# A change to a kernel

A Trainium2 kernel in Tile for eight cores. Each change is traced through the code before it is run; then its result is given, and at the end why.

## The inputs

From the reference program:

~~~python
kernel_name = 'mk_sandwich_d1_jaxref_r8_d90a60'
_drawn_inputs = setup_float32
def setup_float32(seed: int=0):
    np.random.seed(seed)
    _w = jnp.asarray
    def _L0_attn_setup():
        import jax, jax.numpy as jnp
        import numpy as np
        B, S, D = (2, 256, 128)
        H, P = (16, 64)
        NUM_OUT = 128
        key = jax.random.key(0)
        ks = jax.random.split(key, 9)
        sc = 0.05
        return {'x': jax.random.normal(ks[0], (B, S, D), jnp.float32), 'q_w': jax.random.normal(ks[1], (H, P, D), jnp.float32) * sc, 'q_b': jax.random.normal(ks[2], (H, 1, P), jnp.float32) * sc, 'k_w': jax.random.normal(ks[3], (H, P, D), jnp.float32) * sc, 'k_b': jax.random.normal(ks[4], (H, 1, P), jnp.float32) * sc, 'v_w': jax.random.normal(ks[5], (H, P, D), jnp.float32) * sc, 'v_b': jax.random.normal(ks[6], (H, 1, P), jnp.float32) * sc, 'l_w': jax.random.normal(ks[7], (NUM_OUT, P * H), jnp.float32) * sc, 'l_b': jax.random.normal(ks[8], (1, NUM_OUT), jnp.float32) * sc}
    _L0_attn_in = _L0_attn_setup()
    def _L0_ffn_setup():
        import jax, jax.numpy as jnp
        import numpy as np
        B, S, D, FF, E, L = (8, 256, 128, 512, 16, 4)
        def _unipool_layer(xt, router, W1, W2):
            logits = xt @ router
            probs = jax.nn.softmax(logits, axis=-1)
            w = jnp.max(probs, axis=-1)
            idx = jnp.argmax(probs, axis=-1)
            def body(acc, params):
                w1, w2, i = params
                h = jax.nn.silu(xt @ w1) @ w2
                sel = jnp.where(idx == i, w, 0.0)
                return (acc + sel[:, None] * h, None)
            out, _ = jax.lax.scan(body, jnp.zeros_like(xt), (W1, W2, jnp.arange(W1.shape[0])))
            return out
        key = jax.random.key(0)
        k0, k1, k2, k3 = jax.random.split(key, 4)
        x = jax.random.normal(k0, (B, S, D), dtype=jnp.float32)
        routers = jax.random.normal(k1, (L, D, E), dtype=jnp.float32) * 0.02
        W1 = jax.random.normal(k2, (E, D, FF), dtype=jnp.float32) * 0.02
        W2 = jax.random.normal(k3, (E, FF, D), dtype=jnp.float32) * 0.02
        return {'x': x, 'routers': routers, 'W1': W1, 'W2': W2}
    _L0_ffn_in = _L0_ffn_setup()
    _d = {'L0_attn_x': _L0_attn_in['x'], 'L0_attn_q_w': _L0_attn_in['q_w'], 'L0_attn_q_b': _L0_attn_in['q_b'], 'L0_attn_k_w': _L0_attn_in['k_w'], 'L0_attn_k_b': _L0_attn_in['k_b'], 'L0_attn_v_w': _L0_attn_in['v_w'], 'L0_attn_v_b': _L0_attn_in['v_b'], 'L0_attn_l_w': _L0_attn_in['l_w'], 'L0_attn_l_b': _L0_attn_in['l_b'], 'L0_ffn_routers': _L0_ffn_in['routers'], 'L0_ffn_W1': _L0_ffn_in['W1'], 'L0_ffn_W2': _L0_ffn_in['W2']}
    _x0 = _d['L0_attn_x']
    _d['L0_attn_x'] = jax.random.normal(jax.random.fold_in(jax.random.key(0), 1), (4, 512, 128), dtype=_x0.dtype)
    del _x0
    return _d
def setup_float32(seed=0):
    import zlib
    import numpy as np
    out = dict(_drawn_inputs(seed))
    spreads = {}
    factors = {'L0_attn_q_b': 8.0,
     'L0_attn_k_b': 3.369,
     'L0_ffn_routers': 8.0,
     'L0_ffn_W1': 8.0,
     'L0_ffn_W2': 8.0}
    for name, (base, spread) in spreads.items():
        noise = np.random.default_rng([zlib.crc32(name.encode()), seed]).standard_normal(out[name].shape)
        drawn = base * np.exp(spread * noise) if base else spread * noise
        out[name] = jnp.asarray(drawn.astype(out[name].dtype))
    for name, factor in factors.items():
        out[name] = (out[name] * factor).astype(out[name].dtype)
    return out
def setup_inputs():
    return {k: jnp.asarray(v).astype(jnp.bfloat16) for k, v in setup_float32(0).items()}
~~~

## The kernel

This version passes the check below.

~~~python
from concourse import bass, mybir
from concourse.libnrt import (
    PhysicalAddress,
    get_dma_mask_from_physical,
    logical_to_physical_core_id,
)
from concourse.kernels.custom_comms.operand import DstId, remote_transfer
from concourse.masks import make_identity
F32 = mybir.dt.float32
F32R = mybir.dt.float32r
BF = mybir.dt.bfloat16
F16 = mybir.dt.float16
I32 = mybir.dt.int32
A = mybir.ActivationFunctionType
ALU = mybir.AluOpType
X = mybir.AxisListType.X
PSUM = bass.MemoryType.PSUM
def input_shard_spec():
    return {
        "L0_attn_x": (("core_a", "core_b"), None, None),
        "L0_attn_q_w": ("hbm", None, None),
        "L0_attn_k_w": ("hbm", None, None),
        "L0_attn_v_w": ("hbm", None, None),
        "L0_attn_q_b": ("hbm", None, None),
        "L0_attn_k_b": ("hbm", None, None),
        "L0_attn_v_b": ("hbm", None, None),
        "L0_attn_l_w": (None, "hbm"),
    }
C = 32
def ln_stats(nc, pool, x, n, mhalf, tag, nmr=False):
    st = pool.tile([128, n, 6], F32, name=f"st{tag}")
    mv = pool.tile([128, n, 2], F32, name=f"mv{tag}")
    rs = pool.tile([128, n], F32, name=f"rs{tag}")
    for i in range(n):
        nc.vector.bn_stats(out=st[:, i, :], in_=x[:, i, :])
    for i in range(n):
        nc.vector.bn_aggr(out=mv[:, i, :], in_=st[:, i, :])
    nc.vector.tensor_scalar(out=rs[:], in0=mv[:, :, 1], scalar1=1e-5, scalar2=None, op0=ALU.add)
    nc.gpsimd.tensor_tensor(out=rs[:], in0=rs[:], in1=mhalf[:, 0:n], op=ALU.pow)
    nm = None
    if nmr:
        nm = pool.tile([128, n], F32, name=f"nm{tag}")
        nc.vector.scalar_tensor_tensor(out=nm[:], in0=mv[:, :, 0], scalar=-1.0, in1=rs[:], op0=ALU.mult, op1=ALU.mult)
    return mv, rs, nm
def ln_center(nc, pool, x, n, mhalf, tag, w=None):
    st = pool.tile([128, n, 6], F32, name=f"st{tag}")
    mv = pool.tile([128, n, 2], F32, name=f"mv{tag}")
    rs = pool.tile([128, n], F32, name=f"rs{tag}")
    xm = pool.tile([128, n, 128], F32, name=f"xm{tag}")
    for i in range(n):
        nc.vector.bn_stats(out=st[:, i, :], in_=x[:, i, :])
    for i in range(n):
        nc.vector.bn_aggr(out=mv[:, i, :], in_=st[:, i, :])
    if w is None:
        nc.vector.tensor_scalar(out=rs[:], in0=mv[:, :, 1], scalar1=1e-5, scalar2=None, op0=ALU.add)
    else:
        nc.vector.tensor_tensor(out=rs[:], in0=mv[:, :, 1], in1=w[:], op=ALU.mult)
        nc.vector.tensor_tensor(out=rs[:], in0=rs[:], in1=w[:], op=ALU.mult)
        nc.vector.tensor_scalar(out=rs[:], in0=rs[:], scalar1=1e-5, scalar2=None, op0=ALU.add)
    nc.gpsimd.tensor_tensor(out=rs[:], in0=rs[:], in1=mhalf[:, 0:n], op=ALU.pow)
    for i in range(n):
        nc.vector.tensor_scalar(out=xm[:, i, :], in0=x[:, i, :], scalar1=mv[:, i, 0:1], scalar2=w[:, i : i + 1] if w is not None else None,
                                op0=ALU.subtract, **({"op1": ALU.mult} if w is not None else {}))
    return xm, rs
def transfers_to(arm, dst_rank, n_engines):
    base = arm.logical - arm.logical % 8
    pd = logical_to_physical_core_id(base + dst_rank, arm.node_id_4 & 1, trn_type="TRN2")
    ps = arm.pa.phys
    free = get_dma_mask_from_physical(ps, pd)
    mine = [e for e in range(16) if free >> e & 1][:n_engines]
    assert len(mine) == n_engines
    pa = PhysicalAddress.from_phys(pd)
    return [DstId(rid=pa.rid, pnc=pa.pnc)], sum(1 << e for e in mine)
def kernel(tc, ins, outs):
    nc = tc.nc
    x_in = ins["L0_attn_x"]
    out = outs[0]
    with tc.sbuf_pool(name="per", bufs=1) as per, tc.manual_schedule():
        xb = per.tile([128, 4, 128], BF, name="xb")
        nc.sync.dma_start(out=xb[:].rearrange("p (h j) d -> p h j d", h=2),
                          in_=x_in[:, :, :].rearrange("b (h p j) d -> p (b h) j d", h=2, p=128))
        wq = per.tile([128, 4, 128], BF, name="wq")
        wk = per.tile([128, 4, 128], BF, name="wk")
        wv = per.tile([128, 4, 128], BF, name="wv")
        for eng, w, n in ((nc.scalar, wq, "q"), (nc.scalar, wk, "k"), (nc.sync, wv, "v")):
            eng.dma_start(out=w[:], in_=ins[f"L0_attn_{n}_w"][:, :, :].rearrange("h p d -> (h p) d").rearrange("(t p) d -> p t d", p=128))
        mhalf = per.tile([128, 4], F32, name="mhalf")
        nc.vector.memset(mhalf[:], -0.5)
        idf = per.tile([128, 128], F32, name="idf")
        make_identity(nc, idf[:])
        idb = per.tile([128, 128], BF, name="idb")
        nc.vector.tensor_copy(idb[:], idf[:])
        b8 = per.tile([8, 128], BF, name="b8")
        nc.gpsimd.dma_start(out=b8[0:4, :], in_=ins["L0_attn_k_b"][:, :, :].rearrange("(t h) o p -> t (h o p)", h=2))
        nc.gpsimd.dma_start(out=b8[4:8, :], in_=ins["L0_attn_v_b"][:, :, :].rearrange("(t h) o p -> t (h o p)", h=2))
        lw = per.tile([128, 512], BF, name="lw")
        nc.sync.dma_start(out=lw[:], in_=ins["L0_attn_l_w"][:, :])
        lb = per.tile([128, 1], BF, name="lb")
        nc.sync.dma_start(out=lb[:], in_=ins["L0_attn_l_b"][:, :].rearrange("o d -> d o"))
        wr = per.tile([128, 4, 16], BF, name="wr")
        nc.sync.dma_start(out=wr[:], in_=ins["L0_ffn_routers"][:, :, :].rearrange("l d e -> d l e"))
        W = per.tile([128, 16, 1024], BF, name="W")
        for i in range(4):
            e = slice(4 * i, 4 * i + 4)
            nc.sync.dma_start(out=W[:, e, 0:512], in_=ins["L0_ffn_W1"][e, :, :].rearrange("e d f -> d e f"))
            for c in range(4):
                nc.sync.dma_start(out=W[:, e, 512 + c * 128 : 640 + c * 128], in_=ins["L0_ffn_W2"][e, c * 128 : c * 128 + 128, :].rearrange("e p d -> p e d"))
        po = per.tile([128, 512], F32, name="po")
        with tc.sbuf_pool(name="att", bufs=1) as at, \
                tc.tile_pool(name="ps", bufs=1, space=PSUM) as pp:
            def ps_s():
                return pp.tile([128, 512], F32, name="s", tag="s", bufs=4)
            def ps_m(dt=F32):
                return pp.tile([128, 512], dt, name="m", tag="m", bufs=3)
            pso = pp.tile([128, 512], F32, name="pso", tag="o")
            warm = ps_s()
            for _ in range(22):
                nc.tensor.matmul(warm[:, 0:128], idb[:], idb[:], start=True, stop=True)
            cst = {}
            consts = moe_consts(tc, nc, per, idf, cst)
            def some_consts(n):
                for _ in range(n):
                    next(consts, None)
            some_consts(5)
            mv, rs = [], []
            for i in (0, 2):
                m, r, _ = ln_stats(nc, at, xb[:, i : i + 2, :], 2, mhalf, f"a{i}")
                mv += [m[:, 0, :], m[:, 1, :]]
                rs += [r[:, 0:1], r[:, 1:2]]
            nmr = at.tile([128, 1], F32, name="nmr")
            some_consts(7)
            def fill(n):
                for _ in range(n):
                    nc.tensor.matmul(warm[:, 0:128], idb[:], idb[:], start=True, stop=True)
            xn = at.tile([128, 4, 128], F32, name="xn")
            def normalize():
                for i in range(3):
                    if i == 2:
                        nc.vector.scalar_tensor_tensor(out=nmr[:], in0=mv[3][:, 0:1], scalar=-1.0, in1=rs[3], op0=ALU.mult, op1=ALU.mult)
                    nc.vector.tensor_scalar(out=xn[:, i, :], in0=xb[:, i, :], scalar1=mv[i][:, 0:1], scalar2=rs[i], op0=ALU.subtract, op1=ALU.mult)
                nc.scalar.activation(out=xn[:, 3, :], in_=xb[:, 3, :], func=A.Identity, scale=rs[3], bias=nmr[:])
            wT = {}
            for n, w in (("q", wq), ("k", wk)):
                pt = ps_m(BF)
                for t in range(4):
                    nc.tensor.transpose(pt[:, t * 128 : (t + 1) * 128], w[:, t, :], idb[:])
                wT[n] = at.tile([128, 512], BF, name=f"wT{n}")
                if n == "k":
                    normalize()
                nc.scalar.copy(wT[n][:], pt[:])
                fill(6)
            ptb = pp.tile([128, 8], BF, name="ptb", tag="m", bufs=3)
            nc.tensor.transpose(ptb[:], b8[:], idb[0:8, 0:8])
            bT = at.tile([128, 8], F32, name="bT")
            nc.scalar.copy(bT[:], ptb[:])
            lwT = at.tile([128, 4, 128], BF, name="lwT")
            px = [ps_s(), ps_s()]
            for t in range(4):
                nc.tensor.transpose(px[t // 2][:, (t % 2) * 128 : (t % 2) * 128 + 128], xn[:, t, :], idf[:])
            plw = pp.tile([128, 512], BF, name="lwp", tag="s", bufs=4)
            for t in range(4):
                nc.tensor.transpose(plw[:, t * 128 : (t + 1) * 128], lw[:, t * 128 : (t + 1) * 128], idb[:])
            fill(5)
            xh = at.tile([128, 512], BF, name="xh")
            xl = at.tile([128, 512], F16, name="xl")
            for i in range(2):
                nc.scalar.copy(xh[:, 256 * i : 256 * i + 256], px[i][:, 0:256])
            mh = at.tile([128, 1024], BF, name="mh")
            ml = at.tile([128, 1024], F16, name="ml")
            bvr = at.tile([128, 4, 128], BF, name="bvr")
            bias = at.tile([128, 8, 128], F32, name="bias")
            v = at.tile([128, 4, 8, 128], F32, name="v")
            ps = {}
            hi, lo, nm, z, rz, es, vs = {}, {}, {}, {}, {}, {}, {}
            def by_parity(m, j):
                return m[:].rearrange("d (p j o) -> d p j o", p=4, j=2)[:, :, j, :]
            def do_lwT():
                nc.scalar.copy(lwT[:].rearrange("p t o -> p (t o)"), plw[:])
            def do_xl():
                for i in range(2):
                    c = slice(256 * i, 256 * i + 256)
                    nc.vector.tensor_tensor(out=xl[:, c], in0=px[i][:, 0:256], in1=xh[:, c], op=ALU.subtract)
            def do_bvr():
                nc.gpsimd.tensor_copy(bvr[:], bT[:, 4:8].unsqueeze(2).to_broadcast([128, 4, 128]))
            def do_pm(n, p):
                pq = ps[n, p] = ps_m()
                c = slice(p * 128, p * 128 + 128)
                nc.tensor.matmul(pq[:], wT[n][:, c], xh[:], start=True, stop=False)
                nc.tensor.matmul(pq[:], wT[n][:, c], xl[:], start=False, stop=True)
            def do_hi(n, p):
                t = hi[n, p] = at.tile([128, 512], BF, name=f"hi{n}{p}")
                if n == "q":
                    nc.scalar.activation(out=t[:], in_=ps[n, p][:], func=A.Copy, scale=0.125)
                else:
                    nc.scalar.activation(out=t[:], in_=ps[n, p][:], func=A.Identity, bias=bT[:, p : p + 1])
            def do_lo(n, p):
                t = lo[n, p] = at.tile([128, 512], F16, name=f"lo{n}{p}")
                scalar, op = (0.125, ALU.mult) if n == "q" else (bT[:, p : p + 1], ALU.add)
                nc.vector.scalar_tensor_tensor(out=t[:], in0=ps.pop((n, p))[:], scalar=scalar, in1=hi[n, p][:], op0=op, op1=ALU.subtract)
            def do_M():
                ps["M", 0], ps["M", 1] = ps_s(), ps_s()
                for h in range(8):
                    k = slice((h % 2) * 64, (h % 2) * 64 + 64)
                    nc.tensor.matmul(ps["M", h % 2][:, (h // 2) * 128 : (h // 2) * 128 + 128], wv[k, h // 2, :], lwT[k, h // 2, :],
                                     start=True, stop=True, skip_group_check=True)
            def do_mh(j):
                nc.scalar.copy(by_parity(mh, j), ps["M", j][:].rearrange("d (p o) -> d p o", p=4))
            def do_ml(j):
                nc.vector.tensor_tensor(out=by_parity(ml, j), in0=ps.pop(("M", j))[:].rearrange("d (p o) -> d p o", p=4), in1=by_parity(mh, j), op=ALU.subtract)
            def do_B(j):
                pb = ps["B", j] = ps_m()
                for p in range(4):
                    nc.tensor.matmul(pb[:, p * 128 : p * 128 + 128], bvr[64 * j : 64 * j + 64, p, :], lwT[64 * j : 64 * j + 64, p, :],
                                     start=True, stop=True, skip_group_check=True)
            def do_bi(j):
                nc.scalar.copy(bias[:].rearrange("k (p j) o -> k p j o", j=2)[:, :, j, :], ps.pop(("B", j))[:].rearrange("k (p o) -> k p o", p=4))
            def do_vm(j, kt):
                pv = ps["v", j, kt] = ps_m()
                c = slice(j * 512, j * 512 + 512)
                k = slice(kt * 128, kt * 128 + 128)
                nc.tensor.matmul(pv[:], xh[:, k], mh[:, c], start=True, stop=False)
                nc.tensor.matmul(pv[:], xl[:, k], mh[:, c], start=False, stop=False)
                nc.tensor.matmul(pv[:], xh[:, k], ml[:, c], start=False, stop=True)
            def do_ve(j, kt):
                nc.vector.tensor_tensor(out=v[:, kt, 4 * j : 4 * j + 4, :].rearrange("p h o -> p (h o)"), in0=ps.pop(("v", j, kt))[:],
                                        in1=bias[:, 4 * j : 4 * j + 4, :].rearrange("p h o -> p (h o)"), op=ALU.add)
            def do_s(g):
                p, kt = divmod(g, 4)
                kc = slice(kt * 128, kt * 128 + 128)
                ss = ps["s", g] = ps_s(), ps_s()
                for i, (kk, qq) in enumerate(((hi, hi), (hi, lo), (lo, hi))):
                    for s, o in zip(ss, (0, 64)):
                        nc.tensor.matmul(s[:], kk["k", p][o : o + 64, kc], qq["q", p][o : o + 64, :], start=(i == 0), stop=(i == 2))
                nm[g] = at.tile([128, 2], F32, name=f"nm{g}")
                z[g] = at.tile([128, 2], F32, name=f"z{g}")
                es[g] = at.tile([128, 2, 512], F32R, name=f"e{g}")
            def do_r(g, i):
                nc.vector.tensor_reduce(out=nm[g][:, i : i + 1], in_=ps["s", g][i][:], op=ALU.max, axis=X, negate=True)
            def do_e(g, i):
                nc.scalar.activation(out=es[g][:, i, :], in_=ps["s", g][i][:], func=A.Exp, bias=nm[g][:, i : i + 1], accum_out=z[g][:, i : i + 1])
            def do_z(g):
                rz[g] = at.tile([128, 2], F32, name=f"rz{g}")
                nc.vector.reciprocal(rz[g][:], z[g][:])
            def do_w(g):
                p, kt = divmod(g, 4)
                vs[g] = at.tile([128, 2, 128], F32R, name=f"vs{g}")
                nc.gpsimd.tensor_tensor(out=vs[g][:], in0=v[:, kt, 2 * p : 2 * p + 2, :],
                                        in1=rz[g][:].unsqueeze(2).to_broadcast([128, 2, 128]), op=ALU.mult)
                some_consts(2)
            attended = []
            def do_a(g):
                for i in range(2):
                    nc.tensor.matmul(pso[:], vs[g][:, i, :], es[g][:, i, :], start=(not attended and i == 0), stop=(len(attended) == 15 and i == 1))
                attended.append(g)
            order = (
                "lwT bvr xl pmq0 pmk0 hiq0 M hik0 loq0 pmq1 mh1 lok0 B0 mh0 ml1 B1 hiq1 s0 ml0 bi1 bi0 loq1 s1 r00 vm01 r01 e00 pmk1 r11 "
                "e01 vm02 ve01 e11 z0 s2 r10 hik1 ve02 e10 pmq3 lok1 s3 hiq3 r20 z1 vm03 r21 w1 e20 r31 e21 pmq2 ve03 a1 e31 s4 z2 r30 w2 "
                "hiq2 loq3 e30 a2 r40 s6 r41 e40 loq2 e41 vm00 r60 s5 r61 e60 z4 ve00 pmk3 e61 r51 w0 vm10 hik3 r50 s7 e51 w4 lok3 e50 a0 "
                "z6 r71 w6 s13 z5 r70 e71 w5 a6 z3 r130 e70 a4 w3 r131 e130 s15 z7 ve10 w7 e131 vm11 r151 z13 s12 r150 e151 ve11 e150 "
                "pmk2 r120 w13 s14 hik2 r121 e120 a3 lok2 e121 vm13 r140 r141 s11 e140 ve13 e141 a7 r111 s10 r110 e111 z12 vm12 z15 w15 "
                "r100 e110 r101 s8 e100 w12 z11 z14 ve12 e101 a15 w11 r80 s9 z10 w14 r81 e80 a11 r91 e81 w10 a14 r90 e91 a12 z8 w8 a10 "
                "e90 a13 z9 w9 a8 a5 a9 "
            )
            calls = {"lwT": do_lwT, "xl": do_xl, "bvr": do_bvr, "M": do_M}
            for n in "qk":
                for p in range(4):
                    for f, name in ((do_pm, "pm"), (do_hi, "hi"), (do_lo, "lo")):
                        calls[f"{name}{n}{p}"] = (f, n, p)
            for j in range(2):
                for f, name in ((do_mh, "mh"), (do_ml, "ml"), (do_B, "B"), (do_bi, "bi")):
                    calls[f"{name}{j}"] = (f, j)
                for kt in range(4):
                    calls[f"vm{j}{kt}"] = (do_vm, j, kt)
                    calls[f"ve{j}{kt}"] = (do_ve, j, kt)
            for g in range(16):
                for f, name in ((do_s, "s"), (do_z, "z"), (do_w, "w"), (do_a, "a")):
                    calls[f"{name}{g}"] = (f, g)
                for i in range(2):
                    calls[f"r{g}{i}"] = (do_r, g, i)
                    calls[f"e{g}{i}"] = (do_e, g, i)
            for name in order.split():
                f = calls.pop(name)
                f() if callable(f) else f[0](*f[1:])
            assert not calls
            some_consts(99)
            nc.scalar.copy(po[:], pso[:])
            odd = nc.vector.partition_id() % 2
            act = per.tile([128, 1], F32, name="act")
            nc.scalar.activation(out=act[:], in_=mhalf[:, 0:1], func=A.Silu)
        ra = per.tile([128, 256], F32, name="ra")
        with tc.collective(replica_groups=[list(range(8))], shared_outs=[ra[:]], sems=2) as cc:
            passed = cc.remote_sem_update_broadcast(cc.sems[1]).ins
            for arm in tc.SwitchCoreId([mybir.EngineType.Pool], n=512):
                rank = arm.logical % 8
                h = rank & 1
                ids, mask = transfers_to(arm, rank ^ 1, 16)
                cc.remote_dma_fused([remote_transfer(dst_ids=ids, dma_engine_mask=mask, remote_sem=cc.sems[0].sem,
                                                     src=po[:, 256 * (1 - h) : 256 * (1 - h) + 256], dst=ra[:])])
            cc.wait_inc(cc.sems[0], 16, acquire=[ra[:]])
            cc.wait_inc(cc.sems[1], passed.remote_sem_inc(), acquire=[ra[:]])
        x1 = per.tile([128, 2, 128], F32, name="x1")
        xt = per.tile([128, 2, 128], F32, name="xt0")
        with tc.tile_pool(name="px", bufs=1, space=PSUM) as pp:
            att = pp.tile([128, 2, 128], F32, name="att")
            wpx = pp.tile([128, 128], F32, name="wpx")
            def fill(n):
                for _ in range(n):
                    nc.tensor.matmul(wpx[:], idb[:], idb[:], start=True, stop=True)
            fill(28)
            oT = per.tile([128, 256], F32, name="oT")
            nc.vector.scalar_tensor_tensor(out=oT[:], in0=ra[:], scalar=lb[:], in1=po[:, bass.ds(odd * 256, 256)], op0=ALU.add, op1=ALU.add)
            for t in range(2):
                nc.tensor.transpose(att[:, t, :], oT[:, t * 128 : t * 128 + 128], idf[:])
            fill(62)
            xm, rs = ln_center(nc, per, att[:], 2, mhalf, "b")
            for i in range(2):
                nc.vector.scalar_tensor_tensor(out=x1[:, i, :], in0=xm[:, i, :], scalar=rs[:, i : i + 1], in1=xb[:, bass.ds(odd * 2 + i, 1), :].rearrange("p a d -> p (a d)"), op0=ALU.mult, op1=ALU.add)
            xm, rs = ln_center(nc, per, x1[:], 2, mhalf, "c")
            for i in range(2):
                nc.vector.tensor_scalar(out=xt[:, i, :], in0=xm[:, i, :], scalar1=rs[:, i : i + 1], scalar2=None, op0=ALU.mult)
        yb = per.tile([128, 2, 128], BF, name="yb")
        def finish(px, w):
            xm, rs = ln_center(nc, per, px, 2, mhalf, "d", w)
            for i in range(2):
                nc.vector.scalar_tensor_tensor(out=yb[:, i, :], in0=xm[:, i, :], scalar=rs[:, i : i + 1], in1=x1[:, i, :], op0=ALU.mult, op1=ALU.add)
        moe(tc, nc, xt, W, wr, idf, cst, finish)
        every = per.tile([128, 8, 256], BF, name="every")
        parts = [slice(k, k + 32) for k in range(0, 128, 32)]
        with tc.collective(replica_groups=[list(range(8))], shared_outs=[every[k, :, :] for k in parts], sems=4) as cc:
            for k, sem in zip(parts, cc.sems):
                cc.remote_dma_broadcast_einops(every[k, :, :], yb[k, :, :].rearrange("p j d -> p (j d)"), remote_sem=sem, repeat="R p f -> S p R f")
            for k, sem in zip(parts, cc.sems):
                cc.wait_inc(sem, 16, acquire=[every[k, :, :]])
        ov = out[:, :, :].rearrange("b (h p j) d -> p (b h) (j d)", h=2, p=128)
        for i, k in enumerate(parts):
            (nc.sync, nc.scalar)[i % 2].dma_start(out=ov[k, :, :], in_=every[k, :, :])
def moe_consts(tc, nc, per, idf, c):
    ones = per.tile([128, 128], BF, name="c_ones")
    nc.gpsimd.memset(ones[:], 1.0)
    yield
    su = per.tile([128, 128], BF, name="c_su")
    nc.gpsimd.memset(su[:], 1.0)
    yield
    nc.gpsimd.affine_select(out=su[:], in_=su[:], pattern=[[1, 128]], base=0, channel_multiplier=-1,
                            compare_op=ALU.is_gt, fill=0.0)
    yield
    m4 = per.tile([128, 128], BF, name="c_m4")
    nc.gpsimd.tensor_scalar(out=m4[:], in0=idf[:], scalar1=-4096.0, scalar2=None, op0=ALU.mult)
    yield
    idh = per.tile([128, 128], F16, name="c_idh")
    nc.gpsimd.tensor_copy(idh[:], idf[:])
    yield
    onesh = per.tile([128, 128], F16, name="c_onesh")
    nc.gpsimd.memset(onesh[:], 1.0)
    yield
    ti = per.tile([128, 512], I32, name="c_ti")
    tk = per.tile([128, 4], I32, name="c_tk")
    ce = per.tile([1, 16], BF, name="c_ce")
    nc.gpsimd.iota(ti[0:1, 0:16], pattern=[[256, 16]], base=2048, channel_multiplier=0)
    yield
    nc.gpsimd.tensor_copy(ce[:], ti[0:1, 0:16])
    yield
    desc = per.tile([128, 16], F32, name="c_desc")
    nc.gpsimd.iota(ti[:, 0:16], pattern=[[-1, 16]], base=16, channel_multiplier=0)
    yield
    nc.gpsimd.tensor_copy(desc[:], ti[:, 0:16])
    yield
    krow = per.tile([128, 512], F16, name="c_krow")
    nc.gpsimd.iota(ti[:].rearrange("p (e i) -> p e i", i=C), pattern=[[256, 16], [1, C]], base=-2048, channel_multiplier=0)
    yield
    nc.gpsimd.tensor_copy(krow[:], ti[:])
    yield
    kcol = per.tile([128, 4], F32, name="c_kcol")
    for q in range(4):
        nc.gpsimd.iota(tk[32 * q : 32 * q + 32, :], pattern=[[1024, 4]], base=256 * q - 2048, channel_multiplier=1)
        yield
    nc.gpsimd.tensor_copy(kcol[:], tk[:])
    yield
    o32 = per.tile([128, 1], BF, name="c_o32")
    nc.gpsimd.memset(o32[:], 1.0 / 32)
    yield
    cb = per.tile([1, 16], BF, name="c_cb")
    nc.gpsimd.memset(cb[:], -33.0 / 64)
    yield
    tri = per.tile([16, 16], F16, name="c_tri")
    nc.gpsimd.memset(tri[:], 1.0)
    yield
    nc.gpsimd.affine_select(out=tri[:], in_=tri[:], pattern=[[1, 16]], base=0, channel_multiplier=-1,
                            compare_op=ALU.is_ge, fill=0.0)
    yield
    m32 = per.tile([16, 128], F16, name="c_m32")
    nc.gpsimd.memset(m32[:], -32.0)
    yield
    c512 = per.tile([16, 1], F16, name="c_c512")
    nc.gpsimd.memset(c512[:], 512.0)
    yield
    srow = per.tile([16, 256], F16, name="c_srow")
    nc.gpsimd.iota(ti[0:16, 0:256].rearrange("p (s e) -> p s e", e=32), pattern=[[1, 8], [0, 32]], base=0, channel_multiplier=0)
    yield
    nc.gpsimd.tensor_copy(srow[:], ti[0:16, 0:256])
    yield
    am, lex = [], []
    for i in range(2):
        t = per.tile([33, 128], F16, name=f"c_am{i}")
        nc.gpsimd.memset(t[:], 0.0)
        yield
        nc.gpsimd.memset(t[32:33, :], 1.0)
        yield
        am.append(t)
        t = per.tile([33, 256], F16, name=f"c_lex{i}")
        nc.gpsimd.memset(t[:], 0.0)
        yield
        nc.gpsimd.iota(ti[32:33, 0:256], pattern=[[1, 256]], base=32 - 2048, channel_multiplier=0)
        yield
        nc.gpsimd.tensor_copy(t[32:33, :], ti[32:33, 0:256])
        yield
        lex.append(t)
    c.update(ones=ones, su=su, m4=m4, idh=idh, onesh=onesh, ce=ce, desc=desc, krow=krow, kcol=kcol, o32=o32, cb=cb, tri=tri, m32=m32, c512=c512, srow=srow, am=am, lex=lex)
def moe(tc, nc, xt, W, wr, idf, cst, finish, nlayers=4):
    with tc.sbuf_pool(name="moe", bufs=1) as mp, tc.tile_pool(name="mps", bufs=1, space=PSUM) as pp:
        def sb(shape, dt, name, bufs=2):
            return mp.tile(shape, dt, name=name, tag=name, bufs=bufs)
        def pz(shape=(128, 512)):
            return pp.tile(list(shape), F32, name="pz", tag="pz", bufs=3)
        def mm(out, lhsT, rhs, start, stop, **kw):
            nc.tensor.matmul(out, lhsT, rhs, start=start, stop=stop, skip_group_check=True, **kw)
        wrf = mp.tile([128, 4, 16], F32, name="wrf")
        nc.gpsimd.tensor_copy(wrf[:], wr[:])
        def fill(n):
            yd = pp.tile([128, 128], F32, name="y", tag="y", bufs=2)
            for _ in range(n):
                mm(yd[:], cst["ones"][:], cst["ones"][:], True, True)
        px = pp.tile([128, 512], F32, name="pXT", tag="pXT")
        for t in range(2):
            nc.tensor.transpose(px[:, t * 128 : t * 128 + 128], xt[:, t, :], idf[:])
        xT = sb([128, 256], F32, "xT")
        nc.scalar.copy(xT[:], px[:, 0:256])
        xkh = sb([128, 2, 128], BF, "xkh")
        xkl = sb([128, 2, 128], F16, "xkl")
        nc.scalar.copy(xkh[:], xt[:])
        nc.vector.tensor_tensor(out=xkl[:], in0=xt[:], in1=xkh[:], op=ALU.subtract)
        wprev = None
        pending = None
        for l in range(nlayers):
            pr = pp.tile([128, 512], F32, name="pR", tag="pR")
            pkb = pr[:, 256:512]
            pc = pr[0:16, 64:65]
            pcum = pr[0:16, 65:66]
            poff = pr[0:1, 66:74]
            pkc = pr[:, 80:82]
            pl = [pz()[:, 0:16] for _ in range(2)]
            pk = pz()[:, 0:32].rearrange("p (t e) -> p t e", t=2)
            mm(pl[0], xT[:, 0:128], wrf[:, l, :], True, True)
            mm(pl[1], xT[:, 128:256], wrf[:, l, :], True, True)
            for t in range(2):
                mm(pk[:, t, :], cst["ones"][0:1, :], cst["ce"][:], t == 0, False)
            fill(12)
            mx = sb([128, 2], F32, "mx")
            ew = sb([128, 2, 16], F32, "ew")
            m2 = sb([128, 2], F32, "m2")
            raw = sb([128, 2, 16], BF, "raw")
            d = sb([128, 2, 16], F32, "d")
            for t in range(2):
                nc.vector.tensor_reduce(out=mx[:, t : t + 1], in_=pl[t], op=ALU.max, axis=X)
                if pending is not None and t == 0:
                    pending(0)
            for t in range(2):
                nc.vector.scalar_tensor_tensor(out=ew[:, t, :], in0=pl[t], scalar=mx[:, t : t + 1], in1=cst["desc"][:], op0=ALU.is_equal, op1=ALU.mult)
            for t in range(2):
                nc.vector.tensor_reduce(out=m2[:, t : t + 1], in_=ew[:, t, :], op=ALU.max, axis=X)
            for t in range(2):
                nc.vector.tensor_scalar(out=raw[:, t, :], in0=cst["desc"][:], scalar1=m2[:, t : t + 1], scalar2=None, op0=ALU.is_equal)
            for t in range(2):
                nc.vector.tensor_scalar(out=d[:, t, :], in0=pl[t], scalar1=mx[:, t : t + 1], scalar2=None, op0=ALU.subtract)
            for t in range(2):
                mm(pk[:, t, :], cst["m4"][:], raw[:, t, :], False, False)
                if t:
                    mm(pk[:, t, :], cst["ones"][:], raw[:, 0, :], False, False)
                mm(pk[:, t, :], cst["su"][:], raw[:, t, :], False, True)
            mm(pc, cst["cb"][:], cst["ones"][0:1, 0:1], True, False)
            for t in range(2):
                mm(pc, raw[:, t, :], cst["o32"][:], False, t == 1)
            fill(10)
            key = sb([128, 2], F32, "key")
            nc.vector.tensor_reduce(out=key[:], in_=pk, op=ALU.min, axis=X)
            P = sb([128, 2, 768], BF, "P")
            for c in (slice(0, 256), slice(256, 512)):
                if c.start and pending is not None:
                    pending(1)
                for t in range(2):
                    nc.vector.tensor_scalar(out=P[:, t, c], in0=cst["krow"][:, c], scalar1=key[:, t : t + 1], scalar2=None, op0=ALU.is_equal)
            xgh = sb([128, 768], BF, "xgh")
            xgl = sb([128, 768], F16, "xgl")
            am, lex = cst["am"][l % 2], cst["lex"][l % 2]
            nov = sb([16, 2], F32, "nov")
            novh = sb([16, 1], F16, "novh")
            nc.vector.tensor_scalar(out=nov[:, 0:1], in0=pc, scalar1=-31.0 / 64, scalar2=12582912.0, op0=ALU.max, op1=ALU.add)
            nc.vector.tensor_scalar(out=novh[:], in0=nov[:, 0:1], scalar1=12582912.0, scalar2=None, op0=ALU.subtract)
            nc.vector.tensor_scalar(out=nov[:, 1:2], in0=nov[:, 0:1], scalar1=12582912.0, scalar2=None, op0=ALU.subtract)
            dgk = sb([128, 2, 128], F16, "dgk")
            for t in range(2):
                nc.gpsimd.tensor_scalar(out=dgk[:, t, :], in0=cst["idh"][:], scalar1=key[:, t : t + 1], scalar2=None, op0=ALU.mult)
            def gather(half):
                c = slice(half * 256, half * 256 + 256)
                gh = pz()
                gl = pp.tile([128, 512], F32, name="pXT", tag="pXT") if half == 0 else gh
                for gg, o, src in ((gh, 0, xkh), (gl, 256, xkl)):
                    for t in range(2):
                        mm(gg[:, o : o + 256], src[:, t, :], P[:, t, c], t == 0 and (o == 0 or half == 0), t == 1)
                nc.scalar.copy(xgh[:, c], gh[:, 0:256])
                (nc.vector.tensor_copy if half == 0 else nc.scalar.copy)(xgl[:, c], gl[:, 256:512])
            gather(0)
            nc.vector.tensor_scalar(out=am[0:16, :], in0=cst["m32"][:], scalar1=nov[:, 1:2], scalar2=256.0, op0=ALU.mult, op1=ALU.add)
            gather(1)
            mm(pcum, cst["tri"][:], novh[:], True, True)
            cum = sb([16, 1], F32, "cum")
            nc.vector.tensor_copy(cum[:], pcum)
            nc.vector.tensor_scalar(out=lex[0:16, :], in0=cst["srow"][:], scalar1=cum[:], scalar2=None, op0=ALU.is_ge)
            def p_ov():
                for t in range(2):
                    nc.vector.tensor_scalar(out=P[:, t, 512:768], in0=kro[:], scalar1=key[:, t : t + 1], scalar2=None, op0=ALU.is_equal)
            th = sb([128, 2, 16], F32, "th")
            dn = sb([128, 2, 16], F32, "dn")
            w = sb([128, 2], F32, "w")
            def gate_a():
                nc.scalar.activation(out=th[:], in_=d[:], func=A.Tanh, scale=0.5)
                nc.gpsimd.tensor_scalar(out=dn[:], in0=th[:], scalar1=-1.0, scalar2=1.0, op0=ALU.mult, op1=ALU.add)
            def gate_b():
                nc.vector.reciprocal(dn[:], dn[:])
                nc.vector.scalar_tensor_tensor(out=dn[:], in0=th[:], scalar=1.0, in1=dn[:], op0=ALU.add, op1=ALU.mult)
            def gate_c():
                nc.vector.tensor_reduce(out=w[:], in_=dn[:], op=ALU.add, axis=X)
                nc.vector.reciprocal(w[:], w[:])
            S = sb([128, 6, 256], BF, "S")
            kb = sb([128, 256], F16, "kb")
            kcc = sb([128, 2], F32, "kcc")
            def sel_row():
                mm(pkb, cst["onesh"][:], dgk[:].rearrange("p g c -> p (g c)"), True, True)
                nc.scalar.copy(kb[:], pkb)
            def sel_col():
                for g in range(2):
                    mm(pkc[:, g : g + 1], lex[:, g * 128 : g * 128 + 128], am[:, 0:1], True, True)
                nc.scalar.copy(kcc[:], pkc)
            def selector(g):
                kcl = cst["kcol"][:, g : g + 1] if g < 4 else kcc[:, g - 4 : g - 3]
                nc.vector.tensor_scalar(out=S[:, g, :], in0=kb[:], scalar1=kcl, scalar2=None, op0=ALU.is_equal)
            hs, ys = {}, {}
            wob = None
            def wts(g, s):
                return W[:, 4 * g + s, :] if g < 4 else wob[:, 4 * (g - 4) + s, :]
            def w1(g):
                z = pz()
                n = 3 if g == 5 else 4
                for s in range(n):
                    for c in range(4):
                        o = z[:, (s * 4 + c) * 32 : (s * 4 + c) * 32 + 32]
                        cols = slice(g * 128 + s * 32, g * 128 + s * 32 + 32)
                        lw = wts(g, s)[:, c * 128 : c * 128 + 128]
                        mm(o, lw, xgh[:, cols], s == 0 and c == 0, False)
                        mm(o, lw, xgl[:, cols], False, True)
                hf = sb([128, 512], F32, "hf", 3)
                hh = sb([128, 512], BF, "hh", 4)
                hl = sb([128, 512], F16, "hl", 4)
                nc.scalar.activation(out=hh[:, 0 : n * 128], in_=z[:, 0 : n * 128], func=A.Silu)
                nc.scalar.activation(out=hf[:, 0 : n * 128], in_=z[:, 0 : n * 128], func=A.Silu)
                hs[g] = (hh, hl, hf)
            def lo(g):
                hh, hl, hf = hs[g]
                k = 384 if g == 5 else 512
                nc.vector.tensor_tensor(out=hl[:, 0:k], in0=hf[:, 0:k], in1=hh[:, 0:k], op=ALU.subtract)
            yh = sb([128, 6, 128], BF, "yh")
            yl = sb([128, 6, 128], F16, "yl")
            def w2(g):
                y = pp.tile([128, 128], F32, name="y", tag="y", bufs=2) if g < 4 else pz()[:, 0:128]
                n = 3 if g == 5 else 4
                for i, hp in enumerate(hs[g][0:2]):
                    for c in range(4):
                        for s in range(n):
                            mm(y[32 * s : 32 * s + 32, :], hp[:, (s * 4 + c) * 32 : (s * 4 + c) * 32 + 32],
                               wts(g, s)[:, 512 + c * 128 : 640 + c * 128], i == 0 and c == 0, i == 1 and c == 3, tile_position=(0, 32 * s))
                ys[g] = y
            def evac(g):
                y = ys.pop(g)
                k = 96 if g == 5 else 128
                nc.scalar.copy(yh[0:k, g, :], y[0:k, :])
                nc.vector.tensor_tensor(out=yl[0:k, g, :], in0=y[0:k, :], in1=yh[0:k, g, :], op=ALU.subtract)
            last = l == nlayers - 1
            pXk = pp.tile([128, 256], F32, name="pXk", tag="pXk")
            def scatter(g):
                k = 96 if g == 5 else 128
                for t in range(2):
                    c = slice(t * 128, t * 128 + 128)
                    o = pXk[:, c]
                    mm(o, S[0:k, g, c], yh[0:k, g, :], g == 0 and t == 0, False)
                    mm(o, S[0:k, g, c], yl[0:k, g, :], False, g == 5)
            def gather_ov():
                gv = pz()
                k = 0
                for (o, src) in ((0, xkh), (256, xkl)):
                    for t in range(2):
                        mm(gv[:, o : o + 256], src[:, t, :], P[:, t, 512:768], k == 0, t == 1)
                        k += 1
                nc.vector.tensor_copy(xgh[:, 512:768], gv[:, 0:256])
                nc.vector.tensor_copy(xgl[:, 512:768], gv[:, 256:512])
            w1(0)
            mm(poff, cst["c512"][:], lex[0:16, :].rearrange("p (s i) -> p s i", i=32)[:, :, 0], True, True)
            off = sb([1, 8], I32, "off")
            nc.vector.tensor_scalar(out=off[:], in0=poff, scalar1=15.0 * 512, scalar2=None, op0=ALU.min)
            pXT = pp.tile([128, 512], F32, name="pXT", tag="pXT")
            mm(pXT[:, 256:512], am[:], lex[:], True, True)
            kro = sb([128, 256], F16, "kro")
            nc.vector.tensor_copy(kro[:], pXT[:, 256:512])
            wo = sb([128, 8, 512], I32, "wo")
            _, offs = nc.values_load_multi_w_load_instructions(
                off[0:1, :], engines=[mybir.EngineType.Pool], min_val=0, max_val=15 * 512,
                skip_runtime_bounds_check_because="clamped to [0, 15*512] by the min above; a count of experts is not negative")
            for s in range(7):
                nc.gpsimd.tensor_copy(wo[:, s, :], W[:].rearrange("p e f -> p (e f)").bitcast(I32)[:, bass.ds(offs[s], 512)])
            wob = wo[:].rearrange("p s f -> p (s f)").bitcast(BF).rearrange("p (s f) -> p s f", s=8)
            if wprev is not None:
                nc.gpsimd.tensor_tensor(out=d[:], in0=d[:], in1=wprev[:].unsqueeze(2).to_broadcast([128, 2, 16]), op=ALU.mult)
            p_ov()
            w1(1)
            sel_row()
            w1(2)
            lo(0)
            lo(1)
            gather_ov()
            sel_col()
            selector(0)
            selector(1)
            w1(3)
            lo(2)
            w2(0)
            w2(1)
            lo(3)
            evac(0)
            evac(1)
            w1(4)
            w1(5)
            for g in range(2, 6):
                selector(g)
            gate_a()
            scatter(0)
            scatter(1)
            w2(2)
            lo(4)
            lo(5)
            evac(2)
            w2(3)
            evac(3)
            w2(4)
            evac(4)
            gate_b()
            w2(5)
            scatter(2)
            scatter(3)
            scatter(4)
            evac(5)
            gate_c()
            scatter(5)
            if not last:
                fill(2)
                xf = sb([128, 2, 128], F32, "xf")
                pT = [pp.tile([128, 512], F32, name="pXT", tag="pXT"), pz()]
                xT = sb([128, 256], F32, "xT")
                for t in range(2):
                    c = slice(t * 128, t * 128 + 128)
                    nc.scalar.copy(xf[:, t, :], pXk[:, c])
                    nc.tensor.transpose(pT[t][:, 0:128], xf[:, t, :], idf[:])
                for t, copy in enumerate((nc.scalar.copy, nc.vector.tensor_copy)):
                    copy(xT[:, t * 128 : t * 128 + 128], pT[t][:, 0:128])
                fill(4)
            if last:
                finish(pXk[:].rearrange("p (t d) -> p t d", t=2), w)
            else:
                xkh = sb([128, 2, 128], BF, "xkh")
                xkl = sb([128, 2, 128], F16, "xkl")
                for t in range(2):
                    src = pXk[:, t * 128 : t * 128 + 128]
                    nc.scalar.activation(out=xkh[:, t, :], in_=src, func=A.Copy, scale=w[:, t : t + 1])
                def pending(t, pXk=pXk, xkl=xkl, xkh=xkh, w=w):
                    nc.vector.scalar_tensor_tensor(out=xkl[:, t, :], in0=pXk[:, t * 128 : t * 128 + 128], scalar=w[:, t : t + 1],
                                                   in1=xkh[:, t, :], op0=ALU.mult, op1=ALU.subtract)
                wprev = w
~~~

## The check

Each version is built for the chip and then run in the instruction-level simulator with its race detector on. The run must end, and the outputs must be finite and agree with the reference within bounds. A version can fail by a data race, a semaphore race, a deadlock, NaN or inf, wrong values, a read of memory that it has not written, or a refusal by the build. The simulator fills memory that was never written with NaN and refuses most reads of bytes that still belong to an earlier tile. Tile gives a tile its slot at its first write; tiles of one tag take their slots in the order in which the code first writes them, while other ready work may be reordered; a deadlock over slots is found when the kernel is built. The race detector takes semaphore waits and drains, with what follows from them, as order. Queue order serves between TensorE's matmuls and transposes, except in the row-tile case below; on another engine it does not order a compute instruction's write after an earlier compute instruction's read, whatever the distance. It also counts as data races, when nothing orders them, two engines on one PSUM bank and 32-partition quadrant, reads included; two matmuls from different row tiles of one tiling mode into one bank and quadrant; and two Pool instructions in which different Q7 cores both read or both write the same 16 partitions, the cores being counted from each operand's start partition. A wait on an engine's compute instruction covers its earlier compute instructions. Most reads of SBUF or PSUM bytes last written under another tensor's name are refused, padding included.

## Change 1, to the kernel above

~~~diff
--- before.py
+++ after.py
@@ -489,8 +489,8 @@
                     pending(1)
                 for t in range(2):
                     nc.vector.tensor_scalar(out=P[:, t, c], in0=cst["krow"][:, c], scalar1=key[:, t : t + 1], scalar2=None, op0=ALU.is_equal)
-            xgh = sb([128, 768], BF, "xgh")
-            xgl = sb([128, 768], F16, "xgl")
+            xg = sb([128, 2, 768], BF, "xg")
+            xgh, xgl = xg[:, 0, :], xg[:, 1, :]
             am, lex = cst["am"][l % 2], cst["lex"][l % 2]
             nov = sb([16, 2], F32, "nov")
             novh = sb([16, 1], F16, "novh")
@@ -556,8 +556,11 @@
                         o = z[:, (s * 4 + c) * 32 : (s * 4 + c) * 32 + 32]
                         cols = slice(g * 128 + s * 32, g * 128 + s * 32 + 32)
                         lw = wts(g, s)[:, c * 128 : c * 128 + 128]
-                        mm(o, lw, xgh[:, cols], s == 0 and c == 0, False)
-                        mm(o, lw, xgl[:, cols], False, True)
+                        if s or c:
+                            mm(o.unsqueeze(1).to_broadcast([128, 2, 32]), lw, xg[:, :, cols], False, True)
+                        else:
+                            mm(o, lw, xgh[:, cols], True, False)
+                            mm(o, lw, xgl[:, cols], False, True)
                 hf = sb([128, 512], F32, "hf", 3)
                 hh = sb([128, 512], BF, "hh", 4)
                 hl = sb([128, 512], F16, "hl", 4)
~~~

### Trace

1. The hunks.
 - Hunk 1: tiles `xgh` (BF) and `xgl` (F16) become one tile `xg`, `[128, 2, 768]` BF, tag "xg", two slots. `xgh` and `xgl` are now views of its two rows.
 - Hunk 2: in `w1`, 15 of the 16 hi/lo matmul pairs (11 of 12 for g=5) become one matmul. Its moving operand is `xg[:, :, cols]` (2 x 32 columns) and its output is `o` broadcast over a new axis of 2. The pair at s=0, c=0 stays. PSUM tag "pz" and bank use stay the same.

2. Space and shape. Each old tile took 1536 bytes in two slots; `xg` takes 3072 in two slots, so the sum is equal. Every later use of `xgh` and `xgl` slices the views: `xgh[:, c]`, `xgl[:, c]`, `xgh[:, 512:768]`, `xgl[:, 512:768]`, `xgh[:, cols]`, `xgl[:, cols]`. All are two-dimensional, so they work on the views. No other line names the old tiles.

3. Are all columns written before they are read, under the name `xg`? `gather(0)` writes 0:256 of both rows, `gather(1)` writes 256:512, and `gather_ov()` writes 512:768. `w1(0)` reads 0:128 after both gathers, and `w1(3)` reads 384:512. `w1(4)` starts at column 512 and comes after `gather_ov()`. `w1(5)`, with s up to 2, ends at 640+64+32 = 736. Every byte read has a writer.

4. Sync and slots. The fused read needs ACT's write of `xgh` and DVE's write of `xgl` (half 0). Both go through tracked tile `xg`, so Tile makes the waits. Could a coarse overlap between `[2, cols]` and the `gather_ov` writes make a cycle? `w1(0)` to `w1(2)` precede `gather_ov`, and `w1(3)` follows it. Every extra edge points forward in program order, so the worst result is a later start. Layer l+2 takes layer l's slot only after that layer's reads, all traced earlier. No cycle appears.

5. Operand rules. lhsT `lw` is `[128, 128]` BF; moving is 64 columns BF, steps 768 and 1; output is `[128, 2, 32]` with steps 0 and 1, 64 elements, inside one bank. The partition dimension of each is dim 0. The Trainium skill limits a matmul to one bank and 512 columns, and both hold. Its warning about naming a destination element more than once is stated for DMA. For a TensorE output with a step of 0 it does not say, so a refusal cannot be excluded by a rule.

6. What does the double visit compute? First trip, s=0 c=0: `mm(o, lw, xgh[:, cols], True, False)` clears the bits of the whole bank over all four quadrants and sets columns 0:32; the lo matmul then adds. Next, s=0 c=1: o is columns 32:64, bits clear, start False. Moving columns 0 to 31 (hi) find the bit clear, overwrite and set it. Columns 32 to 63 (lo) reach the same addresses, find the bit set, and add, giving hi + lo. A middle trip (s=2, c=1, columns 288:320) and the last (s=3, c=3, columns 480:512) go the same way.

7. Is the kept pair needed? A start=True matmul overwrites at each element, so a fused first one would leave only lo. The code avoids exactly that with `if s or c`. The result does rest on bits being applied as each output element arrives, as the skill describes them element by element. A model that reads all bits before writing would keep lo alone, giving finite wrong values. The printed lines do not settle that.

8. Precision. `xgl` drops from F16 (11 significant bits) to BF (8). It carries the remainder after a BF hi part, so hi + lo goes from roughly 2^-20 to 2^-17 relative, about 8e-6 per element, averaged over 128 products. Direct effect on values is far below a BF output's rounding. Can it flip an argmax in layers 1 to 3? With about 6000 decisions and logit errors of several 1e-6 of their spread, the expected number of flips is around a tenth. Small, not zero.

9. Races in PSUM. The fused matmul is one TensorE instruction using the full array, so no row tiles differ; `z` is read by the Silu activations after the matmuls through tracked tile `z`. Nothing new is unordered.

10. Weighing. Sync, space and coverage close. The riskiest access is the output visited twice in `o.unsqueeze(1).to_broadcast([128, 2, 32])`; the start=True pair at `else:` and the element-wise bits close it. Left over are wrong values, should the bits be applied per instruction, and a refusal of the step of 0. The forecast is a pass, with moderate confidence.

Verdict before the run: it passes the check (chance of passing: 60 in 100).

### Result

The version was refused by the build.

~~~text
AssertionError: Matmult output 0 (pz_1551): the access pattern [[512, 128], [0, 2], [1, 32]] ([step, count] pairs, steps in elements) names some elements more than once. No semaphore wait can go between two writes of one instruction, and bass does not define which of them stays (an accumulating DMA loses additions). Name each element once, or split the instruction into several, each waiting for the one before to complete.
~~~

## Trying a fix

Step 5 leaves this refusal open and step 10 names it. The message's `[0, 2]` is the broadcast axis of `o.unsqueeze(1).to_broadcast([128, 2, 32])`, and `[1, 32]` its columns, so each of the 32 addresses is named twice. A repair must name 64 distinct output columns for the 64 moving columns and add the halves afterwards. Splitting into two matmuls would lose the fusion. Instead, two sets of s (8 blocks of 64 columns) fill one `pz` bank, and one VectorE sum over the hi/lo axis forms the preactivation in SBUF. No block needs accumulation, so the kept first pair becomes fused too. The BF remainder row of step 8 is mended as well: `xg` becomes F16, which the old lo operand already used against the BF weights, and a BF hi value fits its significand.

~~~diff
--- before.py
+++ after.py
@@ -490,5 +490,5 @@
                 for t in range(2):
                     nc.vector.tensor_scalar(out=P[:, t, c], in0=cst["krow"][:, c], scalar1=key[:, t : t + 1], scalar2=None, op0=ALU.is_equal)
-            xg = sb([128, 2, 768], BF, "xg")
+            xg = sb([128, 2, 768], F16, "xg")
             xgh, xgl = xg[:, 0, :], xg[:, 1, :]
             am, lex = cst["am"][l % 2], cst["lex"][l % 2]
@@ -550,21 +550,25 @@
                 return W[:, 4 * g + s, :] if g < 4 else wob[:, 4 * (g - 4) + s, :]
             def w1(g):
-                z = pz()
                 n = 3 if g == 5 else 4
+                zf = sb([128, 512], F32, "zf")
                 for s in range(n):
+                    if s % 2 == 0:
+                        z = pz()
                     for c in range(4):
-                        o = z[:, (s * 4 + c) * 32 : (s * 4 + c) * 32 + 32]
+                        m = (s % 2) * 4 + c
+                        o = z[:, m * 64 : m * 64 + 64].rearrange("p (r i) -> p r i", r=2)
                         cols = slice(g * 128 + s * 32, g * 128 + s * 32 + 32)
                         lw = wts(g, s)[:, c * 128 : c * 128 + 128]
-                        if s or c:
-                            mm(o.unsqueeze(1).to_broadcast([128, 2, 32]), lw, xg[:, :, cols], False, True)
-                        else:
-                            mm(o, lw, xgh[:, cols], True, False)
-                            mm(o, lw, xgl[:, cols], False, True)
+                        mm(o, lw, xg[:, :, cols], True, True)
+                    if s % 2 == 1 or s == n - 1:
+                        b = (s // 2) * 256
+                        k = (s % 2 + 1) * 128
+                        nc.vector.tensor_reduce(out=zf[:, b : b + k].rearrange("p (m i) -> p m i", i=32),
+                                                in_=z[:, 0 : 2 * k].rearrange("p (m r i) -> p m i r", r=2, i=32), op=ALU.add, axis=X)
                 hf = sb([128, 512], F32, "hf", 3)
                 hh = sb([128, 512], BF, "hh", 4)
                 hl = sb([128, 512], F16, "hl", 4)
-                nc.scalar.activation(out=hh[:, 0 : n * 128], in_=z[:, 0 : n * 128], func=A.Silu)
-                nc.scalar.activation(out=hf[:, 0 : n * 128], in_=z[:, 0 : n * 128], func=A.Silu)
+                nc.scalar.activation(out=hh[:, 0 : n * 128], in_=zf[:, 0 : n * 128], func=A.Silu)
+                nc.scalar.activation(out=hf[:, 0 : n * 128], in_=zf[:, 0 : n * 128], func=A.Silu)
                 hs[g] = (hh, hl, hf)
             def lo(g):
~~~

Every matmul now names 64 different columns, 512 per bank, so the refusal goes. Each sum has one PSUM input, and for g=5 its second bank reads only 256 written columns. The tag `pz` keeps three slots; each tile is freed by a sum traced right after its matmuls, so no slot cycle is expected. `zf` adds 4096 bytes per partition. Left over are a shape rule on the strided four-dimensional reduce and numerical bounds; both look unlikely. Chance of passing: 84 in 100.

The patched version passed the check.

The run confirms that outputs naming each column once are accepted and that the outputs stay within bounds with these sums; the patched version was not run on a chip. The patch cures the fault and keeps one matmul per weight block, 16 in a full `w1` group. It gives up adding hi and lo in PSUM: a group now takes two `pz` tiles and VectorE sums before Silu. "512 per bank" is 256 in the second bank for g=5. F16 was not tested alone.

## Why change 1 failed

The rule comes from the message: one instruction may not write an output element twice, since no semaphore wait can separate the two writes. Before the change the hi and lo matmuls were separate instructions. Each named its 32 columns once, and the second added to the first under the PSUM rules for successive matmuls. The Trainium skill's page "DMA: Bandwidth & Descriptors" gives the same rule for a DMA destination, where a source may repeat.

On a chip. The build refuses this version, so no program exists and nothing reaches a chip.

The trace in hindsight. Step 5 reached the deciding operand, with its "steps 0 and 1, 64 elements", and noted that a refusal could not be excluded, but it set the repeated-destination warning aside as one for DMA.

Step 10 then said that the start=True pair and the element-wise bits "close" this access, although no printed line makes a twice-named output legal, and forecast a pass. Step 6 had assumed that second visits accumulate in order. That carries the behaviour of successive matmuls over to two visits inside one. The second sentence of step 7 does the same when it says that a fused start=True matmul would leave only lo: the message says that it is not defined which write stays.

Step 7's alternative, lo alone surviving, is the ambiguity over which write stays, and step 10 ranked it below a pass. Step 8's error sizes hold: for a value near 1 the remainder after BF is at most 2^-8, and the half step just below that is 2^-17 in BF and 2^-20 in F16. They did not decide the result, and since the patched version holds `xg` in F16, its pass does not test the BF remainder. The ranges in steps 2 to 4 recount correctly.

To carry over. When a change reshapes the output pattern of an instruction, for example to fold two accumulating matmuls into one, count the distinct addresses that the pattern names: a matmul output that names an element more than once, as a step of 0 with a count above 1 does, is refused by the build. The rule is about the output; a repeat on a source is a different matter.
